# Weight preparation with one buffer per tile of the projection weights, and a respread depthwise-tap schedule on the vector engine

A Trainium2 kernel in raw Bass, reviewed for correctness before it was run.

## The reference

~~~python
import numpy as np
import jax
import jax.numpy as jnp
def _softmax(x, axis=-1):
    return jax.nn.softmax(x, axis=axis)
def _gelu(x):
    return jax.nn.gelu(x, approximate=True)
def _silu(x):
    return jax.nn.silu(x)
def _sigmoid(x):
    return jax.nn.sigmoid(x)
def _layernorm(x, axis=-1, eps=1e-5):
    m = jnp.mean(x, axis=axis, keepdims=True)
    v = jnp.var(x, axis=axis, keepdims=True)
    return (x - m) / jnp.sqrt(v + eps)
def _scatter_add(tgt, idx, src, axis=0):
    return tgt.at[idx].add(src)
def _segment_sum(src, seg, n):
    return jax.ops.segment_sum(src, seg, n)
kernel_name = 'mk_conv_preact_d1_conv_nhwc768_f6c100'
def setup_inputs(seed: int = 0):
    np.random.seed(seed)
    _w = jnp.asarray
    def _rec_inputs():
        import jax
        import jax.numpy as jnp
        _gk = jax.random.key(seed)
        x = -0.0001538 + 1 * jax.random.normal(jax.random.fold_in(_gk, 1), (8, 32, 32, 768), jnp.float32)
        return x
    x = _rec_inputs()
    def _L0_conv_setup():
        import jax, jax.numpy as jnp
        import numpy as np
        def rotate_every_two(x):
            x1 = x[..., ::2]
            x2 = x[..., 1::2]
            return jnp.stack([-x2, x1], axis=-1).reshape(x.shape)
        def theta_shift(x, sin, cos):
            return x * cos + rotate_every_two(x) * sin
        key = jax.random.key(seed)
        ks = jax.random.split(key, 16)
        B, H, W, C, NH = (8, 32, 32, 768, 12)
        HD = C // NH
        gain = 2 ** (-2.5)
        xavier = lambda k, shp, g: jax.random.normal(k, shp, jnp.float32) * (g * (2.0 / (shp[0] + shp[1])) ** 0.5)
        return {'x': jax.random.normal(ks[0], (B, H, W, C), jnp.float32), 'sin': jax.random.normal(ks[1], (H, W, HD), jnp.float32), 'cos': jax.random.normal(ks[2], (H, W, HD), jnp.float32), 'mask': jax.random.normal(ks[3], (NH, H * W, H * W), jnp.float32), 'wq': xavier(ks[4], (C, C), gain), 'bq': jnp.zeros((C,), jnp.float32), 'wk': xavier(ks[5], (C, C), gain), 'bk': jnp.zeros((C,), jnp.float32), 'wv': xavier(ks[6], (C, C), gain), 'bv': jnp.zeros((C,), jnp.float32), 'lepe_w': jax.random.normal(ks[7], (5, 5, 1, C), jnp.float32) * 0.05, 'lepe_b': jnp.zeros((C,), jnp.float32), 'wo': xavier(ks[8], (C, C), 1.0), 'bo': jnp.zeros((C,), jnp.float32)}
    _L0_conv_all = _L0_conv_setup()
    _L0_conv_in = {k: v for k, v in _L0_conv_all.items() if k in ('sin', 'cos', 'mask', 'wq', 'bq', 'wk', 'bk', 'wv', 'bv', 'lepe_w', 'lepe_b', 'wo', 'bo', )}
    del _L0_conv_all
    return {
        "x": x,
        "L0_conv_sin": _L0_conv_in["sin"],
        "L0_conv_cos": _L0_conv_in["cos"],
        "L0_conv_mask": _L0_conv_in["mask"],
        "L0_conv_wq": _L0_conv_in["wq"],
        "L0_conv_bq": _L0_conv_in["bq"],
        "L0_conv_wk": _L0_conv_in["wk"],
        "L0_conv_bk": _L0_conv_in["bk"],
        "L0_conv_wv": _L0_conv_in["wv"],
        "L0_conv_bv": _L0_conv_in["bv"],
        "L0_conv_lepe_w": _L0_conv_in["lepe_w"],
        "L0_conv_lepe_b": _L0_conv_in["lepe_b"],
        "L0_conv_wo": _L0_conv_in["wo"],
        "L0_conv_bo": _L0_conv_in["bo"],
    }
def reference(x, L0_conv_sin, L0_conv_cos, L0_conv_mask, L0_conv_wq, L0_conv_bq, L0_conv_wk, L0_conv_bk, L0_conv_wv, L0_conv_bv, L0_conv_lepe_w, L0_conv_lepe_b, L0_conv_wo, L0_conv_bo):
    import jax
    import jax.numpy as jnp
    def _L0_conv_ref(x, sin, cos, mask, wq, bq, wk, bk, wv, bv, lepe_w, lepe_b, wo, bo):
        import jax, jax.numpy as jnp
        import numpy as np
        def rotate_every_two(x):
            x1 = x[..., ::2]
            x2 = x[..., 1::2]
            return jnp.stack([-x2, x1], axis=-1).reshape(x.shape)
        def theta_shift(x, sin, cos):
            return x * cos + rotate_every_two(x) * sin
        B, H, W, C = x.shape
        NH = mask.shape[0]
        scaling = (C // NH) ** (-0.5)
        q = x @ wq.T + bq
        k = (x @ wk.T + bk) * scaling
        v = x @ wv.T + bv
        lepe = jax.lax.conv_general_dilated(v, lepe_w, window_strides=(1, 1), padding=[(2, 2), (2, 2)], dimension_numbers=('NHWC', 'HWIO', 'NHWC'), feature_group_count=C) + lepe_b
        qh = q.reshape(B, H, W, NH, -1).transpose(0, 3, 1, 2, 4)
        kh = k.reshape(B, H, W, NH, -1).transpose(0, 3, 1, 2, 4)
        qr = theta_shift(qh, sin, cos).reshape(B, NH, H * W, -1)
        kr = theta_shift(kh, sin, cos).reshape(B, NH, H * W, -1)
        vr = v.reshape(B, H, W, NH, -1).transpose(0, 3, 1, 2, 4).reshape(B, NH, H * W, -1)
        qk = jnp.einsum('bnld,bnmd->bnlm', qr, kr) + mask
        attn = jax.nn.softmax(qk, axis=-1)
        out = jnp.einsum('bnlm,bnmd->bnld', attn, vr)
        out = jnp.swapaxes(out, 1, 2).reshape(B, H, W, -1) + lepe
        return out @ wo.T + bo
    def _gn(v, G=32, eps=1e-5):
        B_, H_, W_, C_ = v.shape
        g = v.reshape(B_, H_, W_, G, C_ // G)
        m = jnp.mean(g, axis=(1, 2, 4), keepdims=True)
        s = jnp.var(g, axis=(1, 2, 4), keepdims=True)
        return ((g - m) / jnp.sqrt(s + eps)).reshape(v.shape)
    def _ln_c(v, eps=1e-6):
        m = jnp.mean(v, axis=-1, keepdims=True)
        s = jnp.var(v, axis=-1, keepdims=True)
        return (v - m) / jnp.sqrt(s + eps)
    def _ln_t(v, eps=1e-5):
        m = jnp.mean(v, axis=-1, keepdims=True)
        s = jnp.var(v, axis=-1, keepdims=True)
        return (v - m) / jnp.sqrt(s + eps)
    def _to_tokens(v):
        B_, H_, W_, C_ = v.shape
        return v.reshape(B_, H_ * W_, C_)
    def _from_tokens(t, like):
        return t.reshape(like.shape)
    x = x + _L0_conv_ref(_gn(x), L0_conv_sin, L0_conv_cos, L0_conv_mask, L0_conv_wq, L0_conv_bq, L0_conv_wk, L0_conv_bk, L0_conv_wv, L0_conv_bv, L0_conv_lepe_w, L0_conv_lepe_b, L0_conv_wo, L0_conv_bo)
    return x
_drawn_inputs = setup_inputs
def setup_inputs(seed=0):
    import zlib
    import numpy as np
    out = dict(_drawn_inputs(seed))
    spreads = {'L0_conv_bq': (0.0, 0.8),
     'L0_conv_bk': (0.0, 0.8),
     'L0_conv_bv': (0.0, 0.1),
     'L0_conv_lepe_b': (0.0, 0.1),
     'L0_conv_bo': (0.0, 0.1)}
    factors = {'L0_conv_sin': 8.0, 'L0_conv_cos': 8.0, 'L0_conv_wq': 8.0, 'L0_conv_wk': 8.0}
    for name, (base, spread) in spreads.items():
        noise = np.random.default_rng([zlib.crc32(name.encode()), seed]).standard_normal(out[name].shape)
        drawn = base * np.exp(spread * noise) if base else spread * noise
        out[name] = jnp.asarray(drawn.astype(out[name].dtype))
    for name, factor in factors.items():
        out[name] = (out[name] * factor).astype(out[name].dtype)
    return out
~~~

## The kernel before

This version passed the check below.

Parts that the change does not touch are left out, as marked.

~~~python
import concourse.bass as bass
from concourse import mybir
from contextlib import ExitStack
FP32, FP16 = mybir.dt.float32, mybir.dt.float16
ALU, ACT = mybir.AluOpType, mybir.ActivationFunctionType
B, SIDE, C, NH = 8, 32, 768, 12
L = SIDE * SIDE
HD = C // NH
P = 128
NT = C // P
HALF = 512
NK = L // P
NQ = 2 * NK
KS = 5
PAD = KS // 2
PSIDE = SIDE + 2 * PAD
TAPS = KS * KS
POOL_TAPS = 14
DVE_TAPS = TAPS - POOL_TAPS
DW_AT = POOL_TAPS - 2
LAG = 2
LATE = 7
GROUPS = 32
W_SCALE = 256.0
P_SCALE = 4096.0
GN_EPS = 1e-5
BIG = 3.0e38
FREE = 1
COL_LB, COL_K, COL_Q, COL_V, COL_O, NCOL = TAPS, TAPS + 1, TAPS + 2, TAPS + 3, TAPS + 4, TAPS + 5
def conv_preact(nc, xt, w3, wo, cols_in, mask, sin_in, cos_in, ident_in, gavg_in, sign_in, out, w_scr):
    with ExitStack() as top:
        g = Shared(nc, top)
        prepare(nc, g, xt, w3, wo, cols_in, sin_in, cos_in, ident_in, gavg_in, sign_in, w_scr)
        main(nc, g, xt, mask, gavg_in, out, w_scr)
class Shared:
    SMALL = NT - 1 + 6
    def __init__(self, nc, ctx):
        def sb(name, shape, dt):
            return ctx.enter_context(nc.sbuf_tensor(name, shape, dt))
        def sem(name):
            return ctx.enter_context(nc.semaphore(name))
        self.nc = nc
        self.wo_sb = sb("wo_sb", [P, NT, 2, C], FP16)
        self.cols = sb("cols", [P, NT, NCOL], FP32)
        self.sin_sb = sb("sin_sb", [P, L], FP32)
# ... lines 46 to 49 left out
        self.xraw = sb("xraw", [P, NT, L], FP32)
        self.xn = self.xraw[:].bitcast(FP16).rearrange("p c (r l) -> p c r l", r=2)
        self.kq = sb("kq", [P, 2, L], FP32)
        self.kq_swap = sb("kq_swap", [P, 2, L], FP32)
# ... lines 54 to 61 left out
        self.sd = sb("sd", [P, NT], FP32)
        self.rs = sb("rs", [P, NT], FP32)
        self.nt1 = sb("nt1", [P, NT], FP32)
        self.nt2 = sb("nt2", [P, NT], FP32)
        self.rstd = sb("rstd", [P, NT], FP32)
        self.shift = sb("shift", [P, NT], FP32)
        self.pj = ctx.enter_context(nc.psum_tensor("pj", [P, HALF], FP32))
        self.mean_ps = self.pj[:, 0:NT]
        self.var_ps = self.pj[:, NT:2 * NT]
        self.s_const = sem("s_const")
        self.gavg_ok = sem("gavg_ok")
        self.x_in = [sem(f"x_in{n}") for n in range(2)]
        self.bn_ok = sem("bn_ok")
        self.st_ok = sem("st_ok")
        self.mean_ok = sem("mean_ok")
        self.tot_ok = sem("tot_ok")
        self.var_ok = sem("var_ok")
        self.sd_ok = sem("sd_ok")
        self.small = sem("small")
        self.aff_ok = sem("aff_ok")
        self.xaff_ok = sem("xaff_ok")
        self.xhi_ok = sem("xhi_ok")
        self.xlo_ok = sem("xlo_ok")
        self.gate = sem("gate")
    def load_gavg(self, sp, gavg_in):
        sp.dma_start(self.gavg, gavg_in).then_inc(self.gavg_ok, 16)
    def load(self, sp, xt, q, n):
        sp.dma_start(self.xraw[:, 3 * n:3 * n + 3, :], xt[q, :, 3 * n:3 * n + 3, :]).then_inc(self.x_in[n], 16)
    def stats(self, dve, c, src):
        for h in range(2):
            self.nc.vector.bn_stats(self.bn[:, c, h, :], src[:, h * HALF:(h + 1) * HALF]).then_inc(self.bn_ok, 1)
    def aggregate(self, dve, q):
        dve.wait_ge(self.bn_ok, q * 2 * NT + 2 * NT)
        dve.sem_inc(self.gate, 1)
        for c in range(NT):
            last = self.nc.vector.bn_aggr(self.st[:, c, :], self.bn[:, c, :, :])
            if c < NT - 1:
                last.then_inc(self.small, 1)
        last.then_inc(self.st_ok, 1)
    def average(self, pe, q, what):
        dst, src, ready, done = ((self.mean_ps, self.st[:, :, 0], self.st_ok, self.mean_ok),
                                 (self.var_ps, self.tot[:], self.tot_ok, self.var_ok))[what]
        if what == 0:
            pe.wait_ge(self.gavg_ok, q * 16 + 16)
        pe.wait_ge(ready, q + 1)
        for m in range(3):
            for k in range(3):
                last = self.nc.tensor.matmul(dst[:, m:NT:3], self.gavg[:, k, m * P:(m + 1) * P],
                                             src[:, k:NT:3], start=(k == 0), stop=(k == 2))
        last.then_inc(done, 1)
    def deviations(self, dve, q):
        nc, base = self.nc, q * self.SMALL + (NT - 1)
        dve.wait_ge(self.mean_ok, q + 1)
        nc.vector.tensor_tensor(self.dev[:], self.st[:, :, 0], self.mean_ps, ALU.subtract).then_inc(self.small, 1)
        dve.wait_ge(self.small, base + 1 + FREE)
        nc.vector.tensor_tensor(self.nt1[:], self.dev[:], self.dev[:], ALU.mult).then_inc(self.small, 1)
        dve.wait_ge(self.small, base + 2 + FREE)
        nc.vector.tensor_tensor(self.tot[:], self.nt1[:], self.st[:, :, 1], ALU.add).then_inc(self.tot_ok, 1)
    def root(self, act, q):
        act.wait_ge(self.var_ok, q + 1)
        self.nc.scalar.activation(self.sd[:], self.var_ps, ACT.Sqrt, bias=self.eps[:, 0:1]).then_inc(self.sd_ok, 1)
    def scale_shift(self, dve, q):
        nc, base = self.nc, q * self.SMALL + (NT - 1)
        dve.wait_ge(self.var_ok, q + 1)
        dve.wait_ge(self.sd_ok, q + 1)
        nc.vector.tensor_scalar(self.var[:], self.var_ps, GN_EPS, -0.5, ALU.add, ALU.mult)
        nc.vector.reciprocal(self.rs[:], self.sd[:]).then_inc(self.small, 1)
        dve.wait_ge(self.small, base + 3 + FREE)
        nc.vector.tensor_tensor(self.nt1[:], self.rs[:], self.rs[:], ALU.mult).then_inc(self.small, 1)
        dve.wait_ge(self.small, base + 4 + FREE)
        nc.vector.tensor_tensor(self.nt2[:], self.nt1[:], self.var[:], ALU.mult).then_inc(self.small, 1)
        dve.wait_ge(self.small, base + 5 + FREE)
        nc.vector.scalar_tensor_tensor(self.rstd[:], self.nt2[:], 1.5, self.rs[:], ALU.add, ALU.mult).then_inc(self.small, 1)
        dve.wait_ge(self.small, base + 6 + FREE)
        nc.vector.scalar_tensor_tensor(self.shift[:], self.mean_ps, -1.0, self.rstd[:], ALU.mult,
                                       ALU.mult).then_inc(self.aff_ok, 1)
    def apply(self, pool, q, c):
        if c == 0:
            pool.wait_ge(self.aff_ok, q + 1)
        if c % 3 == 0:
            pool.wait_ge(self.x_in[c // 3], q * 16 + 16)
        if c >= 3:
            pool.wait_ge(self.xlo_ok, q * NT + (c - 2))
        if c == 0 or c >= 3:
            pool.sem_inc(self.gate, 1)
        self.nc.gpsimd.tensor_scalar(self.tmp[c % 3], self.xraw[:, c, :], self.rstd[:, c:c + 1],
                                     self.shift[:, c:c + 1], ALU.mult, ALU.add).then_inc(self.xaff_ok, 1)
    def high(self, act, q, c):
        act.wait_ge(self.xaff_ok, q * NT + (c + 1))
        self.nc.scalar.activation(self.xn[:, c, 0, :], self.tmp[c % 3], ACT.Copy).then_inc(self.xhi_ok, 1)
    def low(self, dve, q, c):
        dve.wait_ge(self.xhi_ok, q * NT + (c + 1))
        self.nc.vector.tensor_tensor(self.xn[:, c, 1, :], self.tmp[c % 3], self.xn[:, c, 0, :],
                                     ALU.subtract).then_inc(self.xlo_ok, 1)
def prepare(nc, g, xt, w3, wo, cols_in, sin_in, cos_in, ident_in, gavg_in, sign_in, w_scr):
    with ExitStack() as ctx:
        def sb(name, shape, dt):
            return ctx.enter_context(nc.sbuf_tensor(name, shape, dt))
        def sem(name):
            return ctx.enter_context(nc.semaphore(name))
        wraw = sb("wraw", [P, 2, 3 * NT * P], FP32)
        wsplit = sb("wsplit", [P, 2, 3 * NT, 2, P], FP16)
        woraw = sb("woraw", [P, NT, C], FP32)
        w_in = [sem(f"w_in{n}") for n in range(2)]
        w_out = [sem(f"w_out{n}") for n in range(2)]
        w_again = [sem(f"w_again{n}") for n in range(2)]
        wo_in = sem("wo_in")
        w_hi = sem("w_hi")
        w_lo = sem("w_lo")
        eps_ok = sem("eps_ok")
        block = ctx.enter_context(nc.Block())
        @block.sync
        def _(sp):
            g.load(sp, xt, 0, 0)
            g.load_gavg(sp, gavg_in)
            sp.dma_start(wraw[:, 0, :], w3[0]).then_inc(w_in[0], 16)
            g.load(sp, xt, 0, 1)
            sp.dma_start(wraw[:, 1, :], w3[1]).then_inc(w_in[1], 16)
            for j in range(2, NT):
                sp.wait_ge(w_lo, j - 1)
                sp.dma_start(wraw[:, j % 2, :], w3[j]).then_inc(w_in[j % 2], 16)
            sp.dma_start(woraw[:], wo).then_inc(wo_in, 16)
            for dst, src in ((g.cols[:], cols_in), (g.ident[:], ident_in), (g.sign[:], sign_in),
                             (g.sin_sb[0:HD, :], sin_in), (g.sin_sb[HD:P, :], sin_in),
                             (g.cos_sb[0:HD, :], cos_in), (g.cos_sb[HD:P, :], cos_in)):
                sp.dma_start(dst, src).then_inc(g.s_const, 16)
        @block.gpsimd
        def _(pool):
            for j in range(NT):
                if j == 2:
                    for c in range(NT):
                        g.apply(pool, 0, c)
                pool.wait_ge(w_lo, j + 1)
                pool.dma_start(w_scr[j], wsplit[:, j % 2]).then_inc(w_out[j % 2], 16)
                if j < 2:
                    pool.dma_start(w_scr[NT + j], wsplit[:, j]).then_inc(w_again[j], 16)
            for u in range(2):
                pool.wait_ge(w_out[u], 16 * (NT // 2))
        @block.scalar
        def _(act):
            def weights_high(j):
                act.wait_ge(w_in[j % 2], 16 * (j // 2 + 1))
                if j >= 2:
                    act.wait_ge(w_out[j % 2], 16 * (j // 2))
                if j in (2, 3):
                    act.wait_ge(w_again[j - 2], 16)
                nc.scalar.activation(wsplit[:, j % 2, :, 0, :], wraw[:, j % 2, :].rearrange("p (k o) -> p k o", o=P),
                                     ACT.Copy, scale=W_SCALE).then_inc(w_hi, 1)
            weights_high(0)
            weights_high(1)
            act.wait_ge(eps_ok, 1)
            g.root(act, 0)
            for c in range(NT):
                g.high(act, 0, c)
            for j in range(2, NT):
                weights_high(j)
            act.wait_ge(wo_in, 16)
            nc.scalar.activation(g.wo_sb[:, :, 0, :], woraw[:], ACT.Copy, scale=W_SCALE).then_inc(w_hi, 1)
        @block.tensor
        def _(pe):
            for what in range(2):
                g.average(pe, 0, what)
        @block.vector
        def _(dve):
            def weights_low(j):
                dve.wait_ge(w_hi, j + 1)
                nc.vector.scalar_tensor_tensor(
                    wsplit[:, j % 2, :, 1, :], wraw[:, j % 2, :].rearrange("p (k o) -> p k o", o=P), W_SCALE,
                    wsplit[:, j % 2, :, 0, :], ALU.mult, ALU.subtract).then_inc(w_lo, 1)
            dve.sem_inc(g.small, FREE)
            nc.vector.memset(g.eps[:], GN_EPS).then_inc(eps_ok, 1)
            for c in range(NT):
                if c % 3 == 0:
                    dve.wait_ge(g.x_in[c // 3], 16)
                g.stats(dve, c, g.xraw[:, c, :])
            g.aggregate(dve, 0)
            weights_low(0)
            g.deviations(dve, 0)
            weights_low(1)
            g.scale_shift(dve, 0)
            for c in range(NT):
                g.low(dve, 0, c)
            for j in range(2, NT):
                weights_low(j)
            dve.wait_ge(w_hi, NT + 1)
            nc.vector.scalar_tensor_tensor(g.wo_sb[:, :, 1, :], woraw[:], W_SCALE, g.wo_sb[:, :, 0, :],
                                           ALU.mult, ALU.subtract).then_inc(w_lo, 1)
def main(nc, g, xt, mask, gavg_in, out, w_scr):
    fp32, fp16 = FP32, FP16
    cols, sin_sb, cos_sb, sign, ident = g.cols, g.sin_sb, g.cos_sb, g.sign, g.ident
    wo_sb, xn, kq, kq_swap, v_sb, pj, s_const = g.wo_sb, g.xn, g.kq, g.kq_swap, g.v_sb, g.pj, g.s_const
    with ExitStack() as ctx:
        def sb(name, shape, dt):
            return ctx.enter_context(nc.sbuf_tensor(name, shape, dt))
        def pb(name, shape, dt):
            return ctx.enter_context(nc.psum_tensor(name, shape, dt))
        def sem(name):
            return ctx.enter_context(nc.semaphore(name))
        pbias = sb("pbias", [P, NT, 3], fp32)
        biases = sb("biases", [P, 3], fp32)
        w_sb = sb("w_sb", [P, 3, NT, 2, P], fp16)
        kq_hi = sb("kq_hi", [P, 2, L], fp16)
        kq_lo = sb("kq_lo", [P, 2, L], fp16)
        q_stack = sb("q_stack", [P, 2, L], fp16)
        k_hihi = sb("k_hihi", [P, 2, L], fp16)
        k_lolo = sb("k_lolo", [P, 2, L], fp16)
        v_nat = sb("v_nat", [P, NK, 2, 2, HD], fp16)
        mask_sb = sb("mask_sb", [P, 4, L], fp32)
        neg = sb("neg", [P, 2, L], fp32)
        neg_max = sb("neg_max", [P, NQ], fp32)
        rowsum = sb("rowsum", [P, NQ], fp32)
        rowrec = sb("rowrec", [P, NQ], fp32)
        prob = sb("prob", [P, 2, L], fp32)
        pt_hi = sb("pt_hi", [P, 2, L], fp16)
        pt_lo = sb("pt_lo", [P, 2, L], fp16)
        o_hi = sb("o_hi", [P, 2, 4, HD], fp32)
        o_sum = sb("o_sum", [P, 4, HD], fp32)
        o_nat = sb("o_nat", [P, NK, P], fp32)
        v_pad = sb("v_pad", [P, PSIDE, PSIDE], fp32)
        dw_cols = sb("dw_cols", [P, NCOL], fp32)
        dw = sb("dw", [P, L], fp32)
        tap = sb("tap", [P, 2, L], fp32)
        dw_all = sb("dw_all", [P, L], fp32)
        o_split = sb("o_split", [P, NT, 2, L], fp16)
        x_res = sb("x_res", [P, 2, HALF], fp32)
        out_sb = sb("out_sb", [P, 2, HALF], fp32)
        ps = pb("ps", [P, 2, 2, HALF], fp32)
        pt = pb("pt", [P, 2, HALF], fp32)
        pv = pb("pv", [P, 4, 2, HD], fp32)
        s_ready = sem("s_ready")
        s_mask = [sem(f"s_mask{n}") for n in range(4)]
        s_wkq = sem("s_wkq")
        s_wv = sem("s_wv")
        s_proj = sem("s_proj")
        s_pev = sem("s_pev")
        s_bias = sem("s_bias")
        s_swap = [sem(f"s_swap{n}") for n in range(2)]
        s_rot = sem("s_rot")
        s_rhi = sem("s_rhi")
        s_rlo = sem("s_rlo")
        s_rcos = sem("s_rcos")
        s_rsin = sem("s_rsin")
        s_kstack = sem("s_kstack")
        s_qstack = sem("s_qstack")
        s_vt = sem("s_vt")
        s_vhi = sem("s_vhi")
        s_vlo = sem("s_vlo")
        s_vpad = sem("s_vpad")
        s_cols = sem("s_cols")
        s_s = sem("s_s")
        s_min = sem("s_min")
        s_exp = sem("s_exp")
        s_t = sem("s_t")
        s_hi = sem("s_hi")
        s_lo = sem("s_lo")
        s_pv = sem("s_pv")
        s_ohi = sem("s_ohi")
        s_rec = sem("s_rec")
        s_osum = sem("s_osum")
        s_on = sem("s_on")
        s_dw = sem("s_dw")
        s_mul = sem("s_mul")
        s_add = sem("s_add")
        s_ot = sem("s_ot")
        s_ota = sem("s_ota")
        s_othi = sem("s_othi")
        s_otlo = sem("s_otlo")
        s_op = sem("s_op")
        s_oev = sem("s_oev")
# ... lines 331 to 336 left out
        NCONST = 6
# ... lines 338 to 346 left out
        def _(sp):
            sp.dma_start(w_sb[:, 0:2], w_scr[0, :, 0:2]).then_inc(s_wkq, 16)
            sp.dma_start(w_sb[:, 2], w_scr[0, :, 2]).then_inc(s_wv, 16)
            def swap(p, n):
                sp.wait_ge(s_pev, p * 6 + (2 * n + 2))
# ... lines 352 to 367 left out
            def weights_kq(p, j):
                sp.wait_ge(s_proj, p * 6 + 4)
                sp.dma_start(w_sb[:, 0:2], w_scr[j, :, 0:2]).then_inc(s_wkq, 16)
            for n in range(2):
                swap(0, n)
# ... lines 373 to 376 left out
            def step(t, b, j, jn, first, last):
                late = LATE if last else 0
                x_tile = lambda buf: buf[:].rearrange("p a n -> p (a n)")
                for i in range(NQ):
# ... lines 381 to 395 left out
                    if i == 3:
                        sp.wait_ge(s_proj, t * 6 + 6)
                        sp.dma_start(w_sb[:, 2], w_scr[jn, :, 2]).then_inc(s_wv, 16)
                    if i == 8 + late:
                        swap(t + 1, 0)
# ... lines 401 to 421 left out
        @block.gpsimd
        def _(pool):
            def rotate_sin(p, n):
                pool.wait_ge(s_swap[n], p * 32 + 32)
                nc.gpsimd.tensor_tensor(kq_swap[:, n, :], kq_swap[:, n, :], sin_sb[:], ALU.mult).then_inc(s_rsin, 1)
            pool.wait_ge(s_ready, 4)
            for n in range(2):
                rotate_sin(0, n)
            def step(t, b, j, jn, first, last):
                if not first:
                    pool.wait_ge(s_othi, t + FREE)
                    nc.gpsimd.tensor_tensor(o_split[:, j - 1, 1, :], dw_all[:], o_split[:, j - 1, 0, :],
                                            ALU.subtract).then_inc(s_otlo, 1)
                for k in range(1, POOL_TAPS + 1):
                    if last and k == 2:
                        for c in range(NT):
                            g.apply(pool, b + 1, c)
                    for n in range(2):
                        if k == (10 if last else 5 + 6 * n) and not (last and n == 1):
                            rotate_sin(t + 1, n)
                    n = k if k < DW_AT else k - 1
                    if k == DW_AT:
                        pool.wait_ge(s_dw, t * DVE_TAPS + DVE_TAPS)
                    else:
                        pool.wait_ge(s_mul, t * POOL_TAPS + (n + 1))
                    if k == 1:
                        pool.wait_ge(s_otlo, t + FREE)
                    else:
                        pool.wait_ge(s_add, t * POOL_TAPS + (k - 1) + FREE)
                    nc.gpsimd.tensor_tensor(dw_all[:], tap[:, 0] if k == 1 else dw_all[:],
                                            dw[:] if k == DW_AT else tap[:, n % 2], ALU.add).then_inc(s_add, 1)
                if last:
                    rotate_sin(t + 1, 1)
            def after(b):
                for a in range(2 * NT):
                    pool.wait_ge(s_res, b * 2 * NT + (a + 1) + FREE)
                    pool.sem_inc(s_gate[1], 1)
                    pool.dma_start(out[b, :, a // 2, a % 2 * HALF:(a % 2 + 1) * HALF],
                                   out_sb[:, a % 2, :]).then_inc(s_store[a % 2], 16)
                    if a > 0:
                        pool.wait_ge(s_store[(a - 1) % 2], b * 16 * NT + 16 * ((a - 1) // 2 + 1))
                        pool.sem_inc(s_stored, 1)
                pool.wait_ge(s_store[1], b * 16 * NT + 16 * NT)
                pool.sem_inc(s_stored, 1)
            steps(pool, step, after)
        @block.scalar
        def _(act):
# ... lines 469 to 472 left out
            def copy_out(p, a):
                act.wait_ge(s_proj, p * 6 + (a + 1))
                n, half = a // 2, slice(a % 2 * HALF, (a % 2 + 1) * HALF)
                nc.scalar.activation(v_sb[:, half] if n == 2 else kq[:, n, half], pj[:],
                                     ACT.Identity, bias=biases[:, n:n + 1],
                                     scale=(HD ** -0.5 if n == 0 else 1.0) / W_SCALE).then_inc(s_pev, 1)
            def rotated_high(p, n):
                act.wait_ge(s_rot, p * 2 + (n + 1))
# ... lines 481 to 500 left out
            def step(t, b, j, jn, first, last):
# ... lines 502 to 526 left out
                for i in range(NQ + 5):
# ... lines 528 to 546 left out
                    elif last:
                        for k in {4: (2,), 8: (3,), 9: (4,), 10: (5,), 11: (6,), 12: (7,), 13: (8, 9), 14: (10,),
                                  15: (11,), 16: (12,), 17: (13,)}.get(i, ()):
                            tap_products(k)
                    elif 4 <= i < POOL_TAPS:
# ... lines 552 to 556 left out
                    if last:
                        for c in {4: (0,), 5: (1, 2), 6: (3, 4), 7: (5,)}.get(i, ()):
                            g.high(act, b + 1, c)
                if last:
# ... lines 561 to 568 left out
            def after(b):
                for a in range(2 * NT):
# ... lines 571 to 573 left out
                    nc.scalar.activation(out_sb[:, a % 2, :], ps[:, (a // 2) % 2, h, :],
                                         ACT.Identity, bias=cols[:, m, COL_O:COL_O + 1],
                                         scale=1.0 / W_SCALE).then_inc(s_oev, 1)
            steps(act, step, after)
        @block.tensor
        def _(pe):
            TERMS = ((0, 0), (0, 1), (1, 0))
            PER = NT * len(TERMS)
# ... lines 582 to 707 left out
        def _(dve):
# ... lines 709 to 711 left out
            dve.wait_ge(s_const, 16 * (NCONST + 1))
            nc.vector.tensor_scalar(pbias[:, :, 0], cols[:, :, COL_K], HD ** -0.5, None, ALU.mult).then_inc(s_ready, 1)
            nc.vector.tensor_copy(pbias[:, :, 1:3], cols[:, :, COL_Q:COL_V + 1]).then_inc(s_ready, 1)
            nc.vector.tensor_scalar(sin_sb[:], sin_sb[:], sign[:, 0:1], None, ALU.mult).then_inc(s_ready, 1)
            dve.wait_ge(s_ready, 4)
            def rotate_cos(p, n):
                dve.wait_ge(s_swap[n], p * 32 + 32)
                nc.vector.tensor_tensor(kq[:, n, :], kq[:, n, :], cos_sb[:], ALU.mult).then_inc(s_rcos, 1)
            def rotate_sum(p, n):
                dve.wait_ge(s_rcos, p * 2 + (n + 1))
                dve.wait_ge(s_rsin, p * 2 + (n + 1))
                nc.vector.tensor_tensor(kq[:, n, :], kq[:, n, :], kq_swap[:, n, :], ALU.add).then_inc(s_rot, 1)
            def rotated_low(p, n):
                dve.wait_ge(s_rhi, p * 2 + (n + 1))
                nc.vector.tensor_tensor(kq_lo[:, n, :], kq[:, n, :], kq_hi[:, n, :], ALU.subtract).then_inc(s_rlo, 1)
            def value_lows(p):
                for h in range(2):
                    dve.wait_ge(s_vhi, p * 2 + (h + 1))
                    nc.vector.tensor_tensor(v_nat[:, 4 * h:4 * h + 4, :, 1, :],
                                            ps[:, 1, h, :].rearrange("p (k h c) -> p k h c", k=4, h=2),
                                            v_nat[:, 4 * h:4 * h + 4, :, 0, :], ALU.subtract).then_inc(s_vlo, 1)
            for n in range(2):
                rotate_cos(0, n)
                rotate_sum(0, n)
                rotated_low(0, n)
            value_lows(0)
            def step(t, b, j, jn, first, last):
                done = [0]
                image = dw[:].rearrange("p (r c) -> p r c", c=SIDE)
                def taps(n):
                    for _ in range(n):
                        k = done[0]
                        if k >= DVE_TAPS:
                            return
                        w = POOL_TAPS + k
                        r, c = w // KS, w % KS
                        src = v_pad[:, r:r + SIDE, c:c + SIDE]
                        if k == 0:
                            dve.wait_ge(s_vpad, t + 1)
                            dve.wait_ge(s_cols, t + 1)
                            dve.wait_ge(s_add, t * POOL_TAPS + FREE)
                            ins = nc.vector.tensor_scalar(image, src, dw_cols[:, w:w + 1], None, ALU.mult)
                        else:
                            dve.wait_ge(s_dw, t * DVE_TAPS + k)
                            ins = nc.vector.scalar_tensor_tensor(image, src, dw_cols[:, w:w + 1], image,
                                                                 ALU.mult, ALU.add)
                        ins.then_inc(s_dw, 1)
                        done[0] += 1
                def low(i):
                    for h in range(2):
                        dve.wait_ge(s_hi, t * 2 * NQ + (2 * i + h + 1))
                        nc.vector.scalar_tensor_tensor(pt_lo[:, i % 2, h * HALF:(h + 1) * HALF], pt[:, h, :], P_SCALE,
                                                       pt_hi[:, i % 2, h * HALF:(h + 1) * HALF],
                                                       ALU.mult, ALU.subtract).then_inc(s_lo, 1)
                def group(g):
                    h = g // 2
                    dve.wait_ge(s_ohi, t * 4 + (g + 1))
                    nc.vector.reciprocal(rowrec[:, 4 * g:4 * g + 4], rowsum[:, 4 * g:4 * g + 4]).then_inc(s_rec, 1)
                    nc.vector.scalar_tensor_tensor(o_sum[:], pv[:, :, 1, :], 1.0 / P_SCALE, o_hi[:, g % 2],
                                                   ALU.mult, ALU.add).then_inc(s_osum, 1)
                    dve.wait_ge(s_rec, t * 4 + (g + 1))
                    dve.wait_ge(s_osum, t * 4 + (g + 1) + FREE)
                    nc.vector.tensor_tensor(o_nat[:, 4 * (g % 2):4 * (g % 2) + 4, h * HD:(h + 1) * HD], o_sum[:],
                                            rowrec[:, 4 * g:4 * g + 4].unsqueeze(2).to_broadcast([P, 4, HD]),
                                            ALU.mult).then_inc(s_on, 1)
                def output_sum(p):
                    for h in range(2):
                        dve.wait_ge(s_ot, p * 2 + (h + 1))
                        if h == 0:
                            dve.wait_ge(s_add, (p + 1) * POOL_TAPS + FREE)
                        nc.vector.tensor_tensor(dw_all[:, h * HALF:(h + 1) * HALF], pt[:, h, :],
                                                dw_all[:, h * HALF:(h + 1) * HALF], ALU.add).then_inc(s_ota, 1)
                def output_low(p, k):
                    dve.wait_ge(s_othi, p + 1 + FREE)
                    nc.vector.tensor_tensor(o_split[:, k, 1, :], dw_all[:], o_split[:, k, 0, :],
                                            ALU.subtract).then_inc(s_otlo, 1)
                late = LATE if last else 0
                nc.vector.tensor_copy(dw_cols[:], cols[:, j, :]).then_inc(s_cols, 1)
                for i in range(NQ + 5):
                    if i >= LAG + 5 and (i - LAG - 5) % 4 == 0:
                        group((i - LAG - 5) // 4)
                    if i < NQ:
                        dve.wait_ge(s_s, t * NQ + (i + 1))
                        dve.wait_ge(s_exp, t * NQ + max(i - 1, 0) + FREE)
                        dve.wait_ge(s_mask[i % 4], t * 64 + 16 * (i // 4 + 1))
                        dve.sem_inc(s_gate[0], 1)
                        nc.vector.tensor_tensor_reduce(out=neg[:, i % 2, :], in0=ps[:, i % 2].rearrange("p a n -> p (a n)"),
                                                       in1=mask_sb[:, i % 4, :], scale=-1.0, scalar=BIG, op0=ALU.add,
                                                       op1=ALU.min, accum_out=neg_max[:, i:i + 1]).then_inc(s_min, 1)
                    if last and i == 3:
                        g.scale_shift(dve, b + 1)
                    if LAG <= i < NQ + LAG:
                        low(i - LAG)
                    if i == 1 and not first:
                        output_sum(t - 1)
                    if last:
                        if i == 0:
                            g.aggregate(dve, b + 1)
                        if i == 1:
                            g.deviations(dve, b + 1)
                        for c in {5: (0,), 6: (1, 2), 7: (3, 4), 8: (5,)}.get(i, ()):
                            g.low(dve, b + 1, c)
                        taps({0: 2, 2: 1, 3: 1, 4: 1, 9: 2, 10: 1, 11: 1, 12: 1, 13: 1}.get(i, 0))
                    else:
                        taps({0: 2, 2: 1, 3: 1, 4: 2, 5: 1, 6: 1, 9: 1, 11: 1, 12: 1}.get(i, 0))
                        if i == 17:
                            dve.wait_ge(s_xs[0], b * 16 * (NT - 1) + j * 16 + 16)
                            if first:
                                dve.wait_ge(g.small, (b + 1) * g.SMALL + FREE)
                            g.stats(dve, j, x_res[:].rearrange("p a n -> p (a n)"))
                            if first:
                                dve.wait_ge(s_xs[1], b * 16 + 16)
                                g.stats(dve, NT - 1, out_sb[:].rearrange("p a n -> p (a n)"))
                    for n in range(1 if last else 2):
                        if i == 7 + 6 * n + late:
                            rotate_cos(t + 1, n)
                        if i == 8 + 6 * n + late:
                            rotate_sum(t + 1, n)
                        if i == 10 + 5 * n + late:
                            rotated_low(t + 1, n)
                if last:
                    output_sum(t)
                    output_low(t, j)
                value_lows(t + 1)
                if last:
                    rotate_cos(t + 1, 1)
                    rotate_sum(t + 1, 1)
                    rotated_low(t + 1, 1)
            def after(b):
                for a in range(2 * NT):
                    m, h = a // 2, a % 2
                    dve.wait_ge(s_oev, b * 2 * NT + (a + 1) + FREE)
                    dve.wait_ge(s_xr[a % 2], b * 16 * NT + 16 * (a // 2 + 1))
                    nc.vector.tensor_tensor(out_sb[:, a % 2, :], out_sb[:, a % 2, :], x_res[:, a % 2, :],
                                            ALU.add).then_inc(s_res, 1)
            steps(dve, step, after)
def kernel(**inputs):
    import numpy as np
    import concourse.bacc as bacc
    from concourse.bass_utils import run_bass_kernel_spmd
    a = {k.removeprefix("L0_conv_"): np.asarray(v) for k, v in inputs.items()}
    tiles = lambda w: w.reshape(NT, P, NT, P).transpose(0, 3, 2, 1)
    lanes = lambda v: v.reshape(NT, P).T
    f = np.float32
    arrays = {
        "xt": np.concatenate([a["x"], a["x"][:1]]).reshape(B + 1, L, NT, P).transpose(0, 3, 2, 1),
        "w3": np.stack([tiles(a["wk"]), tiles(a["wq"]), tiles(a["wv"])], axis=2).reshape(NT, P, 3 * NT * P),
        "wo": a["wo"].T.reshape(NT, P, C).transpose(1, 0, 2),
        "cols": np.stack([lanes(t) for t in a["lepe_w"].reshape(TAPS, C)]
                         + [lanes(a[n]) for n in ("lepe_b", "bk", "bq", "bv", "bo")], axis=2),
        "mask": a["mask"].reshape(NH, NK, P, L),
        "sin": a["sin"].reshape(L, HD).T,
        "cos": a["cos"].reshape(L, HD).T,
        "ident": np.eye(P, dtype=f),
        "gavg": (np.equal.outer(np.arange(3 * P) // (C // GROUPS), np.arange(3 * P) // (C // GROUPS)).astype(f)
                 * f(GROUPS / C)).reshape(3, P, 3 * P).transpose(1, 0, 2),
        "sign": np.where(np.arange(P) % 2 == 0, -1, 1).astype(f).reshape(P, 1),
    }
    arrays = {k: np.ascontiguousarray(v) for k, v in arrays.items()}
    nc = bacc.Bacc("TRN2", target_bir_lowering=False, num_devices=1)
    fp32, fp16 = mybir.dt.float32, mybir.dt.float16
    d = {k: nc.dram_tensor(f"{k}_in", v.shape, fp32, kind="ExternalInput").ap() for k, v in arrays.items()}
    out = nc.dram_tensor("out_t", (B, P, NT, L), fp32, kind="ExternalOutput").ap()
    w_scr = nc.dram_tensor("w_scr", (NT + 2, P, 3, NT, 2, P), fp16, kind="Internal").ap()
    conv_preact(nc, d["xt"], d["w3"], d["wo"], d["cols"], d["mask"], d["sin"], d["cos"], d["ident"], d["gavg"],
                d["sign"], out, w_scr)
    r = run_bass_kernel_spmd(nc, [{f"{k}_in": v for k, v in arrays.items()}], core_ids=[0])
    got = r.results[0]["out_t"]
    return np.ascontiguousarray(got.transpose(0, 3, 2, 1)).reshape(B, SIDE, SIDE, C)
~~~

## The change

The prepare phase splits six weight tiles into high and low fp16 halves. It now gives every tile its own slot in `wraw` and `wsplit`, so the sync queue can issue all loads up front and the scalar engine no longer waits for earlier stores to drain. One semaphore, `w_out`, counts all eight stores to the DRAM scratch and is waited for once at the end. In the main phase, the eleven depthwise taps that the vector engine computes per step are spread more evenly over the query iterations, to keep softmax work from queueing behind them.

~~~diff
--- before.py
+++ after.py
@@ -158,14 +158,13 @@
         def sb(name, shape, dt):
             return ctx.enter_context(nc.sbuf_tensor(name, shape, dt))
         def sem(name):
             return ctx.enter_context(nc.semaphore(name))
-        wraw = sb("wraw", [P, 2, 3 * NT * P], FP32)
-        wsplit = sb("wsplit", [P, 2, 3 * NT, 2, P], FP16)
+        wraw = sb("wraw", [P, NT, 3 * NT * P], FP32)
+        wsplit = sb("wsplit", [P, NT, 3 * NT, 2, P], FP16)
         woraw = sb("woraw", [P, NT, C], FP32)
-        w_in = [sem(f"w_in{n}") for n in range(2)]
-        w_out = [sem(f"w_out{n}") for n in range(2)]
-        w_again = [sem(f"w_again{n}") for n in range(2)]
+        w_in = [sem(f"w_in{n}") for n in range(NT)]
+        w_out = sem("w_out")
         wo_in = sem("wo_in")
         w_hi = sem("w_hi")
         w_lo = sem("w_lo")
         eps_ok = sem("eps_ok")
@@ -177,10 +176,9 @@
             sp.dma_start(wraw[:, 0, :], w3[0]).then_inc(w_in[0], 16)
             g.load(sp, xt, 0, 1)
             sp.dma_start(wraw[:, 1, :], w3[1]).then_inc(w_in[1], 16)
             for j in range(2, NT):
-                sp.wait_ge(w_lo, j - 1)
-                sp.dma_start(wraw[:, j % 2, :], w3[j]).then_inc(w_in[j % 2], 16)
+                sp.dma_start(wraw[:, j, :], w3[j]).then_inc(w_in[j], 16)
             sp.dma_start(woraw[:], wo).then_inc(wo_in, 16)
             for dst, src in ((g.cols[:], cols_in), (g.ident[:], ident_in), (g.sign[:], sign_in),
                              (g.sin_sb[0:HD, :], sin_in), (g.sin_sb[HD:P, :], sin_in),
                              (g.cos_sb[0:HD, :], cos_in), (g.cos_sb[HD:P, :], cos_in)):
@@ -191,22 +189,17 @@
                 if j == 2:
                     for c in range(NT):
                         g.apply(pool, 0, c)
                 pool.wait_ge(w_lo, j + 1)
-                pool.dma_start(w_scr[j], wsplit[:, j % 2]).then_inc(w_out[j % 2], 16)
+                pool.dma_start(w_scr[j], wsplit[:, j]).then_inc(w_out, 16)
                 if j < 2:
-                    pool.dma_start(w_scr[NT + j], wsplit[:, j]).then_inc(w_again[j], 16)
-            for u in range(2):
-                pool.wait_ge(w_out[u], 16 * (NT // 2))
+                    pool.dma_start(w_scr[NT + j], wsplit[:, j]).then_inc(w_out, 16)
+            pool.wait_ge(w_out, 16 * (NT + 2))
         @block.scalar
         def _(act):
             def weights_high(j):
-                act.wait_ge(w_in[j % 2], 16 * (j // 2 + 1))
-                if j >= 2:
-                    act.wait_ge(w_out[j % 2], 16 * (j // 2))
-                if j in (2, 3):
-                    act.wait_ge(w_again[j - 2], 16)
-                nc.scalar.activation(wsplit[:, j % 2, :, 0, :], wraw[:, j % 2, :].rearrange("p (k o) -> p k o", o=P),
+                act.wait_ge(w_in[j], 16)
+                nc.scalar.activation(wsplit[:, j, :, 0, :], wraw[:, j, :].rearrange("p (k o) -> p k o", o=P),
                                      ACT.Copy, scale=W_SCALE).then_inc(w_hi, 1)
             weights_high(0)
             weights_high(1)
             act.wait_ge(eps_ok, 1)
@@ -225,10 +218,10 @@
         def _(dve):
             def weights_low(j):
                 dve.wait_ge(w_hi, j + 1)
                 nc.vector.scalar_tensor_tensor(
-                    wsplit[:, j % 2, :, 1, :], wraw[:, j % 2, :].rearrange("p (k o) -> p k o", o=P), W_SCALE,
-                    wsplit[:, j % 2, :, 0, :], ALU.mult, ALU.subtract).then_inc(w_lo, 1)
+                    wsplit[:, j, :, 1, :], wraw[:, j, :].rearrange("p (k o) -> p k o", o=P), W_SCALE,
+                    wsplit[:, j, :, 0, :], ALU.mult, ALU.subtract).then_inc(w_lo, 1)
             dve.sem_inc(g.small, FREE)
             nc.vector.memset(g.eps[:], GN_EPS).then_inc(eps_ok, 1)
             for c in range(NT):
                 if c % 3 == 0:
@@ -810,11 +803,11 @@
                         if i == 1:
                             g.deviations(dve, b + 1)
                         for c in {5: (0,), 6: (1, 2), 7: (3, 4), 8: (5,)}.get(i, ()):
                             g.low(dve, b + 1, c)
-                        taps({0: 2, 2: 1, 3: 1, 4: 1, 9: 2, 10: 1, 11: 1, 12: 1, 13: 1}.get(i, 0))
+                        taps({0: 1, 2: 1, 3: 1, 4: 1, 8: 1, 9: 2, 10: 1, 11: 1, 12: 1, 13: 1}.get(i, 0))
                     else:
-                        taps({0: 2, 2: 1, 3: 1, 4: 2, 5: 1, 6: 1, 9: 1, 11: 1, 12: 1}.get(i, 0))
+                        taps({0: 2, 2: 1, 3: 1, 4: 1, 5: 1, 6: 1, 9: 1, 10: 1, 11: 1, 12: 1}.get(i, 0))
                         if i == 17:
                             dve.wait_ge(s_xs[0], b * 16 * (NT - 1) + j * 16 + 16)
                             if first:
                                 dve.wait_ge(g.small, (b + 1) * g.SMALL + FREE)
~~~

## The check

The check is the build for the chip, then a run in the instruction-level simulator with its race detector on. The run must end, and the outputs must be finite and agree with the reference within bounds. The ways it can end:

A. it passes
B. a data race: two accesses to the same memory (SBUF, PSUM or DRAM) that nothing orders, a PSUM bank conflict among them
C. a semaphore race: a wait that different increments can meet, or an increment or clear that is not ordered with a wait and can change what the wait sees
D. deadlock or hang: instructions wait on each other for ever, whether the build finds the cycle, the simulator stops, or the run times out
E. NaN or inf turns up in an output or on the way
F. wrong values: finite, but they differ from the reference by more than the check allows
G. a read of memory that was never written or still holds another tile's data, or an access out of bounds
H. the build refuses the kernel: no space, an operand or instruction that the hardware rules do not allow, or a check of the builder such as low-precision accumulation
I. the chip stops the program with an error

## The review, before the run

**SBUF space.** This is the first thing that could break.
- `wraw` grows to 6 × 2304 × 4 = 55,296 bytes per partition. `wsplit` is 6 × 18 × 2 × 128 × 2 = 55,296. With `woraw` at 18,432, prepare needs 129,024 bytes.
- The tensors listed in `main` come to about 136.5 KB: `o_split` 24,576, `mask_sb` 16,384, `w_sb` 9,216, `neg`, `prob` and `tap` 8,192 each, and so on.
- Both phases sit on top of the same `Shared` tensors, and prepare's stack closes before `main` allocates. The peak is still set by `main`, which already fitted.

**Loads into `wraw`.** Dropping `sp.wait_ge(w_lo, j - 1)` is safe only if no slot is reused. Each `wraw[:, j, :]` is written once, with `w_in[j]` receiving a single 16. `act.wait_ge(w_in[j], 16)` therefore has only one increment that can meet it.

The old wait also held back the `woraw` and constant loads. Their targets (`woraw`, `cols`, `ident`, `sign`, `sin_sb`, `cos_sb`) are not touched by another engine in prepare's shown code until the matching wait. `woraw` is guarded by `wo_in`, and the constants by `s_const` at 112 for seven loads. The definitions of `gavg` and `tmp` are left out. Both are rewritten every image, so they cannot overlie persistent constants.

**Split and store.** `weights_high(j)` writes half 0 of slot j and raises `w_hi`. `weights_low(j)` waits for j + 1, writes half 1 and raises `w_lo`. Pool waits `w_lo` ≥ j + 1 before storing. No later tile overwrites that slot, so the removed `w_out` and `w_again` waits protected nothing that still exists.

**`w_out` count.** There are six stores plus two repeats for j < 2, giving 8 × 16 = 128. The only wait is `pool.wait_ge(w_out, 16 * (NT + 2))`, also 128. Sharing one semaphore among DMAs in flight is harmless because only the full total is waited for. This covers the scratch copies `w_scr[NT]` and `w_scr[NT + 1]`, which the scalar engine used to cover through `w_again`. The block then ends before `main` reads `w_scr` or reuses this SBUF.

**Deadlock in prepare.** Engine order is unchanged and, apart from ACT's wait on `w_in[j]` and Pool's closing wait on `w_out`, waits were only removed. Pool stores tiles 0 and 1, runs the six `apply` calls, then waits for `w_lo` 3. DVE reaches that value after its `low` calls, which need only ACT's `high` and Pool's `apply`.

**Semaphores.** Prepare uses 11 instead of 10, and `main` uses far more. Every DMA semaphore local to prepare is waited to its final value before release.

**Shapes.** `wsplit[:, j]` is still [128, 18, 2, 128], exactly what `wsplit[:, j % 2]` gave. No use of `w_again` or a subscripted `w_out` remains in prepare.

**Tap schedule.** This deserves the least trust, since some consumers are left out.
- `DVE_TAPS` is 25 − 14 = 11.
- The last-step table sums to 1+1+1+1+1+2+1+1+1+1 = 11. The other sums to 2+1+1+1+1+1+1+1+1+1 = 11.
- The final tap stays at i = 13 and i = 12, so Pool's wait for `t * DVE_TAPS + DVE_TAPS` is met at the same place in the DVE stream.
- Tap 0 remains at i = 0 with its waits on `s_vpad`, `s_cols` and `s_add`.
- Each moved tap waits only on `dve.wait_ge(s_dw, t * DVE_TAPS + k)`, DVE's own earlier increment, so moving it adds no cross-engine cycle.
- `dw` has no reader between taps except DVE. Overwriting it for the next step still waits for Pool's complete sum.
- A hidden wait on an intermediate `s_dw` value could see different timing, but nothing shown needs one.

**Numerics.** The taps run in the same order over the same operands, and the weight split is arithmetically identical. Neither part of the change alters a result.

Chances: A 94%, B 2%, C 1%, D 1%, E 0.3%, F 0.5%, G 0.4%, H 0.7%, I 0.1%.

Forecast: A

## The result

The version passed the check.

## Which parts matter

Each of these was run through the same check:

- the change without its part at lines 162 to 167 (from `wraw = sb("wraw", [P, 2, 3 * NT * P], FP32)`) of the kernel before: was refused by the build ("IndexError: index 2 for dimension 1 is out of range [0, 2) for [128, 2, 2304]. Note bass does not support negative indexing. /   line 870, in kernel: conv_preact(nc, d["xt"], d["w3"], d["wo"], d["cols"], d["mask"], d["sin"], d["cos"], d["ident"], d["gavg"], /   line 33, in conv_preact: prepare(nc, g, xt, w3, wo, cols_in, sin_in, cos_in, ident_in, gavg_in, sign_in, w_scr)")
- the change without its part at lines 181 to 182 (from `sp.wait_ge(w_lo, j - 1)`) of the kernel before: deadlocked ("DeadlockException: Deadlock detected! / simulate(): machine quiescent with 15 timeline(s) still parked — deadlock: /   core 0 I-128: parked on SemWait { wait: SyncWait { sync_type: semaphore, id: 118, ant_name: Some("w_in2"), wait_mode: sem_ge_imm, wait_value: Some(16), wait_reg: None }, receive_overhead_ns: 8 }")

## Why

The prepare change holds because the number of slots, the slot index and the load semaphore moved together, which leaves the removed waits no reuse to guard. The two runs with a part left out show two of these couplings.

**Slots and indices.** `wraw = sb("wraw", [P, NT, 3 * NT * P], FP32)` has one slot per tile, and load, split and store all use index `j`. With the old two-slot declarations kept, the build refused the kernel: "index 2 for dimension 1 is out of range [0, 2) for [128, 2, 2304]". That shape is the old `wraw`. In code order the first such access is the sync load with j = 2.

**Load semaphore.** Each `w_in[j]` gets one increment of 16, from `sp.dma_start(wraw[:, j, :], w3[j]).then_inc(w_in[j], 16)` for j from 2 and from the two unchanged load lines for tiles 0 and 1, and has one wait, `act.wait_ge(w_in[j], 16)`. The run that kept the old load lines deadlocked, parked on "w_in2" at 16.
- In code order, ACT does `weights_high(0)`, `weights_high(1)`, `root` and six `high` calls. In `weights_high(2)` it then waits for `w_in[2]`.
- Sync's remaining loads raise only `w_in[j % 2]`, so nothing ever raises `w_in[2]`. ACT waits on an increment that does not exist.
- By the code, DVE then waits for `w_hi` 3 and Pool for `w_lo` 3. Sync's restored wait at j = 4 asks for `w_lo` 3 as well, so the constant loads behind it are never issued. The message prints only one of the 15 parked timelines.

**Waits removed before the high split.** The old waits kept ACT from writing a slot that a store was still reading. No `wsplit` slot is written by two tiles now, so there is nothing left to guard. Keeping `j % 2` in `wsplit` while dropping these waits would leave ACT's write and Pool's store unordered (not run).

**Split and store.** `dve.wait_ge(w_hi, j + 1)` orders the low half after the high half. `pool.wait_ge(w_lo, j + 1)` orders the store after both.

**End of prepare.** Eight stores raise `w_out` by 16 each, and `pool.wait_ge(w_out, 16 * (NT + 2))` asks for 128. The DMA page of the Trainium skill says that an intermediate value does not tell which bytes have landed. The shared semaphore is sound because only the full total is waited for. A wait for `16 * NT`, or 96, could be met by increments of any of the eight stores while others are still landing (not run).

**Space.** Prepare's own tensors grow from 55,296 to 129,024 bytes per partition. The tensors printed in `main` sum to 136,652. The stack closes between the phases, so `main` still sets the peak, with 7,628 bytes to spare by this count.

**Taps.** Both new tables sum to 11, which is `DVE_TAPS`, and the last tap stays at i = 13 or i = 12. A table summing to 10 would leave Pool short at `pool.wait_ge(s_dw, t * DVE_TAPS + DVE_TAPS)` (not run). A larger sum is cut off by `if k >= DVE_TAPS:`. The taps keep their order, and each moved one waits only for DVE's own previous increment.

**Not settled.** No run isolates the tap tables, the `w_out` total or the removed ACT waits; the pass covers them only together. That every engine leaves prepare before `main` reuses the memory rests on the block boundary, which no printed line spells out. Nothing shown measures whether the kernel became faster.

## On a chip

The pass does not show timing on a chip: with the loads no longer held back, more DMAs can be in flight, and Pool's stores need descriptors that the SBUF page of the Trainium skill says GpSimd cannot write while the vector engine holds their shared port in a 2-port mode. That affects time and not order, since the code waits for full semaphore totals. No chip run is shown.

## The review in hindsight

The forecast was right. The deciding step was to treat every removed wait as a guard on slot reuse and then show that no slot is reused: "Each `wraw[:, j, :]` is written once, with `w_in[j]` receiving a single 16." The deadlocked run confirms the other side of that sentence, because `w_in[2]` without its own increment stops the kernel.

The space count, 129,024 bytes against about 136.5 KB for `main`, closed the likeliest reason for a refusal. The `w_out` total of 128 and both tap sums of 11 were worked with numbers and hold.

The review named the tap schedule as the place deserving least trust and found no line that the move could upset. The whole version passing agrees with that, though no run tests the tables alone. No real flaw shows in the argument.

## What to carry to other kernels

When a rotating buffer becomes one slot per item, check that the declaration, every index, the semaphore list and the load that raises each semaphore all change together. Here old declarations gave a refused build, and old load lines gave a wait that nothing could meet. Before accepting a deleted wait, name the reuse it guarded and confirm that no later write reaches that slot, and check what the instructions queued behind the wait touch now that they can start earlier. Where several DMAs in flight together share a semaphore, count all of them and wait only for the full total.
